# A change to a kernel

A Trainium2 kernel in Tile for eight cores. Each change is traced through the code before it is run; then its result is given, and at the end why.

## The inputs

From the reference program:

~~~python
kernel_name = 'mk_adaln_d1_jaxref_r4_0fc955'
~~~

The reference program's inputs, by name, type and shape, before any split over the cores:

~~~text
L0_attn_x: bfloat16 [2, 2048, 256]
L0_attn_ln_w: bfloat16 [256]
L0_attn_ln_b: bfloat16 [256]
L0_attn_f_W_in: bfloat16 [1024, 256]
L0_attn_f_W_conv: bfloat16 [512, 4]
L0_attn_f_b_conv: bfloat16 [512]
L0_attn_f_W_x: bfloat16 [48, 512]
L0_attn_f_W_dt: bfloat16 [512, 16]
L0_attn_f_b_dt: bfloat16 [512]
L0_attn_f_A_log: bfloat16 [512, 16]
L0_attn_f_D: bfloat16 [512]
L0_attn_f_W_out: bfloat16 [256, 512]
L0_attn_b_W_in: bfloat16 [1024, 256]
L0_attn_b_W_conv: bfloat16 [512, 4]
L0_attn_b_b_conv: bfloat16 [512]
L0_attn_b_W_x: bfloat16 [48, 512]
L0_attn_b_W_dt: bfloat16 [512, 16]
L0_attn_b_b_dt: bfloat16 [512]
L0_attn_b_A_log: bfloat16 [512, 16]
L0_attn_b_D: bfloat16 [512]
L0_attn_b_W_out: bfloat16 [256, 512]
L0_ffn_gate_w: bfloat16 [8, 256]
L0_ffn_w1: bfloat16 [8, 256, 256]
L0_ffn_b1: bfloat16 [8, 256]
L0_ffn_w2: bfloat16 [8, 256, 256]
L0_ffn_b2: bfloat16 [8, 256]
L0_ffn_w3: bfloat16 [8, 256, 256]
L0_ffn_b3: bfloat16 [8, 256]
L0_ffn_sw1: bfloat16 [512, 256]
L0_ffn_sw2: bfloat16 [512, 256]
L0_ffn_sw3: bfloat16 [256, 512]
L0_c: bfloat16 [2, 256]
L0_wmod: bfloat16 [256, 1536]
~~~

## The kernel

This version passes the check below.

~~~python
import contextlib
import numpy as np
import concourse.bass as bass
import concourse.tile as tile
from concourse import mybir
F32 = mybir.dt.float32
BF16 = mybir.dt.bfloat16
AF = mybir.ActivationFunctionType
ALU = mybir.AluOpType
T, D, DI, NS, R = 2048, 256, 512, 8, 16
CH = 512
NCH = T // CH
EPS = 1e-5
def input_shard_spec():
    return {}
def _core_tables():
    eye = np.eye(128, dtype=np.float32)
    rev = eye[::-1].copy()
    tab = np.zeros((8, 128, 3 * 128 + 4), np.float32)
    for pid in range(8):
        dr, nh = (pid // 2) % 2, pid % 2
        tab[pid, :, 0:128] = rev if dr else eye
        tab[pid, :, 128:256] = eye * (1 - dr)
        tab[pid, :, 256:384] = eye * dr
        tab[pid, :, 384] = 1 - dr
        tab[pid, :, 385] = dr
        tab[pid, :, 386] = 1 - nh
    return tab
def kernel(tc, ins, outs):
    nc = tc.nc
    out = outs[0]
    xf = ins["L0_attn_x"][:, :, :].rearrange("b t d -> (b t) d")
    P = lambda d, n: ins["L0_attn_%s_%s" % (d, n)]
    G = lambda n: ins["L0_ffn_" + n]
    pid = nc.sync.partition_id()
    b_own = pid // 4
    dr = (pid // 2) % 2
    nh = pid % 2
    pid_v = nc.scalar.partition_id()
    dr_v = (pid_v // 2) % 2
    tab = nc.inline_tensor(_core_tables(), name="core_tab")
    eye_rev = np.concatenate([np.eye(128, dtype=np.float32), np.eye(128, dtype=np.float32)[::-1]], axis=1)
    cst = nc.inline_tensor(np.ascontiguousarray(eye_rev), name="eye_rev")
    ET = mybir.EngineType
    with contextlib.ExitStack() as es:
        cp = es.enter_context(tc.tile_pool(name="const", bufs=1))
        wk = es.enter_context(tc.tile_pool(name="work", bufs=2, reuse_waits="tile"))
        dp = es.enter_context(tc.tile_pool(name="dram", bufs=2, space=bass.MemoryType.DRAM))
        pm = es.enter_context(tc.tile_pool(name="pm", bufs=4, space=bass.MemoryType.PSUM))
        pb = es.enter_context(tc.tile_pool(name="pb", bufs=3, space=bass.MemoryType.PSUM))
        py = es.enter_context(tc.tile_pool(name="py", bufs=1, space=bass.MemoryType.PSUM))
        es.enter_context(tc.manual_schedule(engines={ET.PE, ET.Activation, ET.DVE, ET.Pool, ET.SP}))
        pro = tc.tile_pool(name="pro", bufs=1)
        pp = pro.__enter__()
        wide = [False]
        cnt = [0]
        def mm():
            if wide[0]:
                cnt[0] += 1
                if cnt[0] % 2:
                    return pb.tile([128, 512], F32, name="pd", tag="pd")
            return pm.tile([128, 512], F32, name="mm", tag="mm")
        xts = {}
        def load_x(c):
            xt = xts[c] = wk.tile([128, 4, 256], BF16, name="xt")
            for j in range(4):
                i = c * 4 + j
                off = b_own * T + i * 128 + dr * (1920 - 256 * i)
                nc.sync.dma_start(out=xt[:, j, :], in_=xf[bass.ds(off, 128), :])
        load_x(0)
        cT = pp.tile([128, 2, 3], BF16, name="cT")
        c_in = ins["L0_c"]
        for k in range(2):
            nc.scalar.dma_start(out=cT[:, k, 0:2], in_=c_in[:, k * 128:(k + 1) * 128].rearrange("b p -> p b"))
            nc.sync.dma_start(out=cT[:, k, 2:3], in_=c_in[bass.ds(b_own, 1), k * 128:(k + 1) * 128].rearrange("b p -> p b"))
        sel_f = pp.tile([128, 388], F32, name="sel_f")
        nc.sync.dma_start(out=sel_f[:], in_=tab[bass.ds(pid, 1), :, :].rearrange("o p f -> (o p) f"))
        wmod = pp.tile([128, 2, 1536], BF16, name="wmod")
        wm_in = ins["L0_wmod"][:, :].rearrange("(k p) f -> p k f", p=128)
        nc.scalar.dma_start(out=wmod[:, :, 0:512], in_=wm_in[:, :, 0:512])
        NV = 4 + 1 + 1 + 1 + NS
        vv, win, wxp, wdt, wou = {}, {}, {}, {}, {}
        r = lambda ap: ap.rearrange("(k p) f -> p k f", p=128)
        r1 = lambda ap: ap.rearrange("(k p o) -> p k o", p=128, o=1)
        for d in "fb":
            vv[d] = pp.tile([128, 4, NV], BF16, name="vec_" + d)
            win[d] = pp.tile([128, 8, 256], BF16, name="win_" + d)
            nc.scalar.dma_start(out=vv[d][:, :, 0:4], in_=r(P(d, "W_conv")[:, :]))
            nc.sync.dma_start(out=win[d][:, 0:4, :], in_=P(d, "W_in")[0:512, :].rearrange("(k p) f -> p k f", p=128))
        lnw = pp.tile([128, 2, 2], BF16, name="lnw")
        for i, n in enumerate(("ln_w", "ln_b")):
            nc.gpsimd.dma_start(out=lnw[:, :, i:i + 1], in_=ins["L0_attn_" + n][:].rearrange("(k p o) -> p k o", p=128, o=1))
        for d in "fb":
            t = vv[d]
            nc.gpsimd.dma_start(out=t[:, :, 4:5], in_=r1(P(d, "b_conv")[:]))
            wxp[d] = pp.tile([32, 512], BF16, name="wxp_" + d)
            nc.sync.dma_start(out=wxp[d][0:16, :], in_=P(d, "W_x")[0:16, :])
            nc.sync.dma_start(out=wxp[d][16:24, :], in_=P(d, "W_x")[bass.ds(nh * NS + 32, NS), :])
            nc.sync.dma_start(out=wxp[d][24:32, :], in_=P(d, "W_x")[bass.ds(nh * NS + 16, NS), :])
        for d in "fb":
            t = vv[d]
            wdt[d] = pp.tile([128, 4, 16], BF16, name="wdt_" + d)
            nc.gpsimd.dma_start(out=wdt[d][:], in_=P(d, "W_dt")[:, :].rearrange("(k p) f -> p k f", p=128))
            nc.sync.dma_start(out=t[:, :, 5:6], in_=r1(P(d, "b_dt")[:]))
            nc.sync.dma_start(out=t[:, :, 6:7], in_=r1(P(d, "D")[:]))
            nc.sync.dma_start(out=t[:, :, 7:7 + NS], in_=r(P(d, "A_log")[:, bass.ds(nh * NS, NS)]))
            wou[d] = pp.tile([128, 2, 512], BF16, name="wou_" + d)
        nc.sync.dma_start(out=wmod[:, :, 512:1536], in_=wm_in[:, :, 512:1536])
        for d in "fb":
            nc.sync.dma_start(out=win[d][:, 4:8, :], in_=P(d, "W_in")[512:1024, :].rearrange("(k p) f -> p k f", p=128))
        load_x(1)
        for d in "fb":
            nc.sync.dma_start(out=wou[d][:], in_=P(d, "W_out")[:, :].rearrange("(k p) f -> p k f", p=128))
        sel = pp.tile([128, 384], BF16, name="sel")
        perm_t = cp.tile([128, 128], BF16, name="perm")
        perm, S0, S1 = perm_t[:], sel[:, 128:256], sel[:, 256:384]
        m0, m1, h0 = sel_f[:, 384:385], sel_f[:, 385:386], sel_f[:, 386:387]
        er = cp.tile([128, 256], BF16, name="er")
        eye, rev = er[:, 0:128], er[:, 128:256]
        mhalf = cp.tile([128, 4], F32, name="mhalf")
        ones = ones_k = cp.tile([128, 512], BF16, name="ones")
        nc.vector.memset(ones[:], 1.0)
        warm = py.tile([128, 512], F32, name="warm", tag="yp")
        def warm_pe(n):
            for _ in range(n):
                nc.tensor.matmul(warm[:], ones[:, 0:128], ones[:], start=True, stop=True)
        warm_pe(12)
        nc.gpsimd.memset(mhalf[:], -0.5)
        nc.gpsimd.affine_select(eye, ones[:, 0:128], pattern=[[1, 128]], compare_op=ALU.is_equal, fill=0.0, base=0, channel_multiplier=-1)
        nc.gpsimd.affine_select(rev, ones[:, 0:128], pattern=[[1, 128]], compare_op=ALU.is_equal, fill=0.0, base=-127, channel_multiplier=1)
        cS = cp.tile([128, 2, 3], BF16, name="cS")
        nc.scalar.activation(cS[:], cT[:], AF.Silu)
        ps = mm()
        for k in range(2):
            nc.tensor.matmul(ps[:], cS[:, k, 2:3].to_broadcast([128, 128]), wmod[:, k, 0:512], start=(k == 0), stop=(k == 1))
        sa_o = cp.tile([128, 256], F32, name="sa_o")
        ca_o = cp.tile([128, 256], F32, name="ca_o")
        nc.scalar.activation(ca_o[:], ps[:, 256:512], AF.Identity, bias=1.0)
        nc.scalar.copy(sa_o[:], ps[:, 0:256])
        def ln_stats(src, n, tagp):
            st = wk.tile([128, n, 6], F32, name="st", tag="st" + tagp)
            mv = wk.tile([128, n, 2], F32, name="mv", tag="mv" + tagp)
            for j in range(n):
                nc.vector.bn_stats(st[:, j, :], src[:, j, :])
                nc.vector.bn_aggr(mv[:, j, :], st[:, j, :])
            ve = wk.tile([128, n], F32, name="ve", tag="ve" + tagp)
            rs = wk.tile([128, n], F32, name="rs", tag="rs" + tagp)
            nc.gpsimd.tensor_scalar(ve[:], mv[:, :, 1], EPS, None, op0=ALU.add)
            nc.gpsimd.tensor_tensor(rs[:], ve[:], mhalf[:, 0:n], op=ALU.pow)
            return mv, rs
        def ln_norm(dst, src, mv, rs, n, act=False):
            if act:
                nb = wk.tile([128, n], F32, name="nb")
                nc.gpsimd.tensor_tensor(nb[:], mv[:, :, 0], rs[:], op=ALU.mult)
                nc.gpsimd.tensor_scalar(nb[:], nb[:], -1.0, None, op0=ALU.mult)
                yield
                yield
                for j in range(n):
                    nc.scalar.activation(dst[:, j, :], src[:, j, :], AF.Identity, scale=rs[:, j:j + 1], bias=nb[:, j:j + 1])
                return
            for j in range(n):
                nc.vector.tensor_scalar(dst[:, j, :], src[:, j, :], mv[:, j, 0:1], rs[:, j:j + 1], op0=ALU.subtract, op1=ALU.mult)
        def bc4(t, n):
            return t[:].unsqueeze(1).to_broadcast([128, n, 256])
        vec = cp.tile([128, 4, NV], F32, name="vec")
        negA = cp.tile([128, 4, NS], F32, name="negA")
        dD = cp.tile([128, 4, 128], BF16, name="dD")
        lnwf = cp.tile([128, 2, 2], F32, name="lnwf")
        wxT = cp.tile([128, 2, 4, 512], BF16, name="wxT")
        wzT = cp.tile([128, 2, 512], BF16, name="wzT")
        wpT = cp.tile([128, 4, 136], BF16, name="wpT")
        wdT = cp.tile([128, 512], BF16, name="wdT")
        woT = cp.tile([128, 4, 256], BF16, name="woT")
        car = cp.tile([128, 4, NS], F32, name="car")
        snd = [cp.tile([128, 8, 256], BF16, name="snd%d" % i) for i in range(2)]
        def prep_conv():
            nc.vector.tensor_scalar(vec[:, :, 0:4], vv["f"][:, :, 0:4], m0, None, op0=ALU.mult)
            nc.vector.scalar_tensor_tensor(vec[:, :, 0:4], vv["b"][:, :, 0:4], m1, vec[:, :, 0:4], op0=ALU.mult, op1=ALU.add)
            nc.vector.tensor_copy(lnwf[:], lnw[:])
            dg = {}
            for j in range(4):
                for d in "fb":
                    t = pp.tile([128, 4, 128], BF16, name="dg_%s%d" % (d, j))
                    for k in range(4):
                        if j < 2:
                            nc.vector.tensor_scalar(t[:, k, :], S0 if d == "f" else S1, vec[:, k, j:j + 1], None, op0=ALU.mult)
                        else:
                            nc.scalar.mul(t[:, k, :], S0 if d == "f" else S1, vec[:, k, j:j + 1])
                    dg[d, j] = t
            def go():
                for j in range(4):
                    for i in range(2):
                        ps = mm()
                        for k in range(4):
                            for s, d in enumerate("fb"):
                                nc.tensor.matmul(ps[:, k * 128:(k + 1) * 128], win[d][:, k, i * 128:(i + 1) * 128], dg[d, j][:, k, :], start=(s == 0), stop=(s == 1))
                        if i:
                            nc.vector.tensor_copy(wxT[:, i, j, :], ps[:])
                        else:
                            nc.scalar.copy(wxT[:, i, j, :], ps[:])
            return go
        def prep_rest():
            nc.vector.tensor_scalar(vec[:, :, 4:NV], vv["f"][:, :, 4:NV], m0, None, op0=ALU.mult)
            nc.vector.scalar_tensor_tensor(vec[:, :, 4:NV], vv["b"][:, :, 4:NV], m1, vec[:, :, 4:NV], op0=ALU.mult, op1=ALU.add)
            ps = mm()
            for k in range(4):
                for s, d in enumerate("fb"):
                    nc.tensor.matmul(ps[:, k * 32:(k + 1) * 32], wxp[d][:, k * 128:(k + 1) * 128], (S0, S1)[s][0:32, 0:32], start=(s == 0), stop=(s == 1))
            nc.gpsimd.memset(wpT[:], 0.0)
            nc.vector.tensor_copy(wpT[:, :, 0:24], ps[:, 0:128].rearrange("p (k f) -> p k f", k=4)[:, :, 0:24])
            nc.vector.tensor_copy(wpT[:, :, 128:136], ps[:, 0:128].rearrange("p (k f) -> p k f", k=4)[:, :, 24:32])
            ps = mm()
            for k in range(4):
                for s, d in enumerate("fb"):
                    nc.tensor.matmul(ps[0:16, k * 128:(k + 1) * 128], wdt[d][:, k, :], (S0, S1)[s], start=(s == 0), stop=(s == 1))
            nc.gpsimd.memset(wdT[:], 0.0)
            nc.vector.tensor_copy(wdT[0:16, :], ps[0:16, :])
        def prep_z():
            for i in range(2):
                ps = mm()
                for k in range(4):
                    for s, d in enumerate("fb"):
                        nc.tensor.matmul(ps[:, k * 128:(k + 1) * 128], win[d][:, 4 + k, i * 128:(i + 1) * 128], (S0, S1)[s], start=(s == 0), stop=(s == 1))
                nc.scalar.copy(wzT[:, i, :], ps[:])
                yield
        def prep_out():
            Dh = cp.tile([128, 4, 1], F32, name="Dh")
            nc.gpsimd.tensor_scalar(Dh[:], vec[:, :, 6:7], h0, None, op0=ALU.mult)
            for k in range(4):
                nc.gpsimd.tensor_scalar(dD[:, k, :], eye, Dh[:, k, :], None, op0=ALU.mult)
        def prep_wo():
            for k in range(4):
                ps = mm()
                for i in range(2):
                    for s, d in enumerate("fb"):
                        nc.tensor.matmul(ps[:, i * 128:(i + 1) * 128], wou[d][:, i, k * 128:(k + 1) * 128], (S0, S1)[s], start=(s == 0), stop=(s == 1))
                nc.scalar.copy(woT[:, k, :], ps[:, 0:256])
                yield
        xnTs, fr = {}, {}
        def lnpart(c):
            xt = xts[c]
            hn = wk.tile([128, 4, 256], BF16, name="hn", bufs=1)
            h_ = wk.tile([128, 4, 256], BF16, name="h_", bufs=1)
            xnT = xnTs[c] = wk.tile([128, 2, 3 + CH], BF16, name="xnT", bufs=3)
            if c == 0:
                nc.gpsimd.memset(xnT[:, :, 0:3], 0.0)
            else:
                nc.gpsimd.tensor_copy(xnT[:, :, 0:3], xnTs[c - 1][:, :, CH:CH + 3])
            mv, rs = ln_stats(xt, 4, "a")
            yield
            yield "D"
            if c > 0:
                yield
            if c == 0:
                for j in range(4):
                    hf = wk.tile([128, 2, 256], F32, name="hf", bufs=1)[:, 0, :]
                    nc.vector.scalar_tensor_tensor(hf, xt[:, j, :], mv[:, j, 0:1], ca_o[:], op0=ALU.subtract, op1=ALU.mult)
                    nc.vector.scalar_tensor_tensor(h_[:, j, :], hf, rs[:, j:j + 1], sa_o[:], op0=ALU.mult, op1=ALU.add)
            else:
                yield from ln_norm(hn, xt, mv, rs, 4, act=True)
                yield
                for j in range(0, 4, 2):
                    hf = wk.tile([128, 2, 256], F32, name="hf", bufs=1)
                    nc.gpsimd.tensor_tensor(hf[:], hn[:, j:j + 2, :], bc4(ca_o, 2), op=ALU.mult)
                    yield
                    nc.gpsimd.tensor_tensor(h_[:, j:j + 2, :], hf[:], bc4(sa_o, 2), op=ALU.add)
                    yield
                yield
                yield
            mv, rs = ln_stats(h_, 4, "b")
            yield
            yield
            yield from ln_norm(hn, h_, mv, rs, 4, act=c > 0)
            yield
            for k in range(2):
                ps = mm()
                for j in range(4):
                    nc.tensor.matmul(ps[:, j * 128:(j + 1) * 128], hn[:, j, k * 128:(k + 1) * 128], perm, start=True, stop=True)
                nc.scalar.activation(xnT[:, k, 3:3 + CH], ps[:], AF.Identity, scale=lnwf[:, k, 0:1], bias=lnwf[:, k, 1:2])
                yield
        def front(c):
            f = fr[c] = {}
            xnT = xnTs[c]
            xc = f["xc"] = wk.tile([128, 4, CH], BF16, name="xc")
            sz = f["sz"] = wk.tile([128, 4, CH], BF16, name="sz")
            dt = f["dt"] = wk.tile([128, 4, CH], BF16, name="dt")
            dtu = wk.tile([128, 4, CH], BF16, name="dtu", bufs=1)
            uT = f["uT"] = wk.tile([128, 4, 512], BF16, name="uT")
            Cb = f["Cb"] = wk.tile([128, 8, CH], BF16, name="Cb")
            dbc = wk.tile([128, CH], BF16, name="dbc", bufs=1)
            BT = wk.tile([128, 32], BF16, name="BT")
            bcd = dp.tile([8, CH], BF16, name="bcd")
            dB = f["dB"] = []
            pxc = {}
            def conv(k, q):
                if q == 0:
                    pxc[k] = mm()
                for i in range(2):
                    nc.tensor.matmul(pxc[k][:], wxT[:, i, q, k * 128:(k + 1) * 128], xnT[:, i, q:q + CH], start=(q == 0 and i == 0), stop=(q == 3 and i == 1))
            def silu_x(k):
                nc.scalar.activation(xc[:, k, :], pxc.pop(k)[:], AF.Silu, bias=vec[:, k, 4:5])
            def zmm(k):
                ps = pxc[4 + k] = mm()
                for i in range(2):
                    nc.tensor.matmul(ps[:], wzT[:, i, k * 128:(k + 1) * 128], xnT[:, i, 3:3 + CH], start=(i == 0), stop=(i == 1))
            def silu_z(k):
                ps = pxc.pop(4 + k)
                nc.scalar.activation(sz[:, k, :], ps[:], AF.Silu)
            def xproj():
                ps = pxc["x"] = mm()
                for k in range(4):
                    nc.tensor.matmul(ps[:], wpT[:, k, 0:128], xc[:, k, :], start=(k == 0), stop=(k == 3))
            def xevac():
                nc.vector.tensor_copy(dbc[:], pxc.pop("x")[:])
                nc.sync.dma_start(out=bcd[:], in_=dbc[16:24, :])
                for g in range(2):
                    nc.sync.dma_start(out=Cb[:, g * 4:g * 4 + 4, :], in_=bcd[g * 4:g * 4 + 4, :].unsqueeze(0).to_broadcast([128, 4, CH]))
            def bproj():
                ps = pxc["b"] = mm()
                for j in range(4):
                    for k in range(4):
                        nc.tensor.matmul(ps[:, j * 8:(j + 1) * 8], xc[:, k, j * 128:(j + 1) * 128], wpT[:, k, 128:136], start=(k == 0), stop=(k == 3))
            def bevac():
                nc.vector.tensor_copy(BT[:], pxc.pop("b")[:, 0:32])
            def diag(j):
                t = wk.tile([128, NS, 128], BF16, name="diag", bufs=8)
                nc.gpsimd.affine_select(t[:], BT[:, j * 8:(j + 1) * 8].unsqueeze(2).to_broadcast([128, NS, 128]), pattern=[[0, NS], [1, 128]], compare_op=ALU.is_equal, fill=0.0, base=0, channel_multiplier=-1)
                dB.append(t)
            def dtproj(k):
                ps = mm()
                nc.tensor.matmul(ps[:], wdT[:, k * 128:(k + 1) * 128], dbc[:], start=True, stop=True)
                nc.scalar.activation(dt[:, k, :], ps[:], AF.Softplus, bias=vec[:, k, 5:6])
            def u(k, eng):
                eng.tensor_tensor(dtu[:, k, :], dt[:, k, :], xc[:, k, :], op=ALU.mult)
            def uTk(k):
                ps = mm()
                for j in range(4):
                    nc.tensor.matmul(ps[:, j * 128:(j + 1) * 128], dtu[:, k, j * 128:(j + 1) * 128], eye, start=True, stop=True)
                nc.scalar.copy(uT[:, :, k * 128:(k + 1) * 128], ps[:].rearrange("p (j f) -> p j f", j=4))
            if c == 0:
                for k in range(4):
                    for q in range(4):
                        conv(k, q)
                    silu_x(k)
                xproj()
                bproj()
                xevac()
                bevac()
                for j in range(4):
                    diag(j)
                for k in range(4):
                    dtproj(k)
                u(0, nc.vector)
                uTk(0)
                f["dt_ok"], f["uT_ok"] = True, 3
                yield "go"
                for k in range(1, 4):
                    u(k, nc.vector)
                    uTk(k)
                    yield
                yield "hold"
                for k in range(0, 4, 2):
                    zmm(k)
                    zmm(k + 1)
                    yield
                    silu_z(k)
                    silu_z(k + 1)
                yield "free"
                return
            for k in range(3):
                for q in range(4):
                    conv(k, q)
                    yield
            yield "hold"
            for k in range(3):
                silu_x(k)
            conv(3, 0)
            conv(3, 1)
            yield
            conv(3, 2)
            conv(3, 3)
            zmm(0)
            yield
            silu_x(3)
            silu_z(0)
            zmm(1)
            zmm(2)
            yield
            silu_z(1)
            silu_z(2)
            zmm(3)
            xproj()
            yield
            silu_z(3)
            bproj()
            xevac()
            yield
            bevac()
            for k in range(4):
                dtproj(k)
            f["dt_ok"] = True
            yield "free"
            for k in range(4):
                u(k, nc.gpsimd)
                yield
                diag(k)
                if k > 0:
                    uTk(k - 1)
                yield
            f["uT_ok"] = 2
            yield
            uTk(3)
            f["uT_ok"] = 3
            yield
        def run(g):
            for _ in g:
                pass
        modf = cp.tile([128, 2, 2, 256], F32, name="modf")
        modb = cp.tile([128, 4, 2, 256], BF16, name="modb")
        modr = {}
        for b in range(2):
            for i, n in enumerate(("ca", "cb")):
                modr[n, b] = modf[:, i, b, :]
            for i, n in enumerate(("sa", "ga", "sb", "gb")):
                modr[n, b] = modb[:, i, b, :]
        def mods():
            mrow = pp.tile([2, 6, 256], F32, name="mrow")
            mrb = pp.tile([2, 6, 256], BF16, name="mrb")
            for f in range(3):
                ps = mm()
                for k in range(2):
                    nc.tensor.matmul(ps[0:2, :], cS[:, k, 0:2], wmod[:, k, f * 512:(f + 1) * 512], start=(k == 0), stop=(k == 1))
                for i in range(2):
                    m = 2 * f + i
                    nc.scalar.activation(mrow[:, m, :], ps[0:2, i * 256:(i + 1) * 256], AF.Identity, bias=1.0 if m in (1, 4) else 0.0)
                yield
            g_ = mrow[:, 2:6:3, :]
            t1 = pp.tile([2, 2, 256], F32, name="t1")
            t2 = pp.tile([2, 2, 256], F32, name="t2")
            nc.vector.tensor_scalar(t1[:], g_, 0.0, 2.0, op0=ALU.is_ge, op1=ALU.mult)
            nc.vector.tensor_scalar(t1[:], t1[:], 1.0, None, op0=ALU.subtract)
            nc.vector.tensor_tensor(t2[:], g_, t1[:], op=ALU.mult)
            nc.vector.scalar_tensor_tensor(g_, t2[:], 0.25, t1[:], op0=ALU.max, op1=ALU.mult)
            yield
            nc.scalar.copy(mrb[:], mrow[:])
            mdf = dp.tile([2, 6, 256], F32, name="mdf")
            mdb = dp.tile([2, 6, 256], BF16, name="mdb")
            nc.sync.dma_start(out=mdf[:], in_=mrow[:])
            nc.sync.dma_start(out=mdb[:], in_=mrb[:])
            for i, m in enumerate((1, 4)):
                nc.sync.dma_start(out=modf[:, i, :, :], in_=mdf[:, m, :].unsqueeze(0).to_broadcast([128, 2, 256]))
            for i, m in enumerate((0, 2, 3, 5)):
                nc.sync.dma_start(out=modb[:, i, :, :], in_=mdb[:, m, :].unsqueeze(0).to_broadcast([128, 2, 256]))
            yield
        g0 = lnpart(0)
        while next(g0) != "D":
            pass
        nc.vector.tensor_copy(sel[:], sel_f[:, 0:384])
        nc.vector.tensor_copy(perm, sel_f[:, 0:128])
        pc = prep_conv()
        next(g0)
        pc()
        run(g0)
        prep_rest()
        g0 = front(0)
        l1 = lnpart(1)
        next(l1)
        next(l1)
        next(l1)
        for v in g0:
            if v == "go":
                break
        nc.scalar.activation(negA[:], vec[:, :, 7:7 + NS], AF.Exp)
        nc.vector.tensor_scalar(negA[:], negA[:], -1.0, None, op0=ALU.mult)
        prep_out()
        ffw, K = {}, {}
        def ffn_loads(fp):
            for n in ("w1", "w3", "w2"):
                ffw[n] = fp.tile([128, 2, 2048], BF16, name=n + "T")
                nc.sync.dma_start_transpose(out=ffw[n][:], in_=G(n)[:, :, :].rearrange("e r c -> (e r) c"))
            for n in ("sw1", "sw2"):
                ffw[n] = fp.tile([128, 2, 512], BF16, name=n + "T")
                nc.sync.dma_start_transpose(out=ffw[n][:], in_=G(n)[:, :])
            ffw["sw3"] = fp.tile([128, 4, 256], BF16, name="sw3T")
            nc.sync.dma_start_transpose(out=ffw["sw3"][:], in_=G("sw3")[:, :])
            K["b3d"] = fp.tile([128, 8, 256], BF16, name="b3d")
            nc.gpsimd.memset(K["b3d"][:], 0.0)
            K["e"] = fp.tile([128, 2, 8], F32, name="ebase")
            nc.gpsimd.memset(K["e"][:], float(np.e))
            K["msk"] = fp.tile([128, 2, 128], BF16, name="msk")
            nc.gpsimd.memset(K["msk"][:], 0.0)
            K["wgt"] = fp.tile([128, 2, 128], BF16, name="wgt")
            nc.gpsimd.memset(K["wgt"][:], 0.0)
            for e in range(8):
                nc.sync.dma_start(out=K["b3d"][e:e + 1, e, :], in_=G("b3")[e:e + 1, :])
            for rd in range(2):
                xd = K["xd", rd] = fp.tile([128, 2, 256], BF16, name="xd%d" % rd)
                for b in range(2):
                    if rd == 0:
                        off = b * T + 512 + pid * 128
                    else:
                        off = b * T + pid * 128 + b_own * 1024
                    nc.sync.dma_start(out=xd[:, b, :], in_=xf[bass.ds(off, 128), :])
        def ffn_prep(fp):
            bn = wk.tile([128, 4, 256], BF16, name="bn", tag="h_", bufs=1)
            for i, n in enumerate(("b1", "b2", "gate_w")):
                nc.sync.dma_start(out=bn[0:8, i, :], in_=G(n)[:, :])
            for _ in range(4):
                yield
            ps = mm()
            for i in range(3):
                for k in range(2):
                    nc.tensor.matmul(ps[:, (2 * i + k) * 8:(2 * i + k + 1) * 8], bn[0:8, i, k * 128:(k + 1) * 128], eye[0:8, 0:8], start=True, stop=True)
            K["b12"] = fp.tile([128, 4, 8], F32, name="b12")
            K["gwT"] = fp.tile([128, 2, 8], BF16, name="gwT")
            nc.scalar.copy(K["b12"][:], ps[:, 0:32].rearrange("p (k e) -> p k e", k=4))
            nc.scalar.copy(K["gwT"][:], ps[:, 32:48].rearrange("p (k e) -> p k e", k=2))
            yield
            for rd in range(2):
                xd = K["xd", rd]
                h1 = K["h1", rd] = fp.tile([128, 2, 256], F32, name="h1_%d" % rd)
                mv, rs = ln_stats(xd, 2, "f")
                yield
                yield
                yield
                yield from ln_norm(h1, xd, mv, rs, 2)
                yield
                for b in range(2):
                    nc.gpsimd.tensor_tensor(h1[:, b, :], h1[:, b, :], modr["ca", b], op=ALU.mult)
                    nc.gpsimd.tensor_tensor(h1[:, b, :], h1[:, b, :], modr["sa", b], op=ALU.add)
                    yield
        ALLC = [list(range(8))]
        def a2a(fp, rd):
            rcv = fp.tile([128, 8, 256], BF16, name="rcv", tag="rcv")
            with tc.collective(replica_groups=ALLC, shared_outs=[rcv[:]], sems=1) as cc:
                (rs_,) = cc.sems
                inc = cc.remote_dma_broadcast_einops(rcv[:], snd[rd][:], remote_sem=rs_, rearrange="R p S c -> S p R c")
                cc.wait_inc(rs_, inc, acquire=[rcv[:]])
            return rcv
        def ffn(fp, rd, rcv):
            xd, h1 = K["xd", rd], K["h1", rd]
            x1 = wk.tile([128, 2, 256], F32, name="x1", tag="hf", bufs=1)
            h2 = fp.tile([128, 2, 256], BF16, name="h2")
            for b in range(2):
                ps = mm()
                for i in range(4):
                    nc.tensor.matmul(ps[:, 0:256], rev if i >= 2 else eye, rcv[:, 4 * b + i, :], start=(i == 0), stop=(i == 3))
                nc.vector.scalar_tensor_tensor(h1[:, b, :], ps[:, 0:256], 0.5, h1[:, b, :], op0=ALU.mult, op1=ALU.add)
                nc.vector.tensor_tensor(h1[:, b, :], h1[:, b, :], modr["ga", b], op=ALU.mult)
                nc.vector.tensor_tensor(x1[:, b, :], xd[:, b, :], h1[:, b, :], op=ALU.add)
                yield
            mv, rs = ln_stats(x1, 2, "f")
            yield
            yield
            yield from ln_norm(h1, x1, mv, rs, 2)
            for b in range(2):
                nc.vector.tensor_tensor(h1[:, b, :], h1[:, b, :], modr["cb", b], op=ALU.mult)
                nc.vector.tensor_tensor(h2[:, b, :], h1[:, b, :], modr["sb", b], op=ALU.add)
            yield
            h2T = fp.tile([128, 2, 256], BF16, name="h2T")
            ps = mm()
            for k in range(2):
                for b in range(2):
                    nc.tensor.matmul(ps[:, k * 256 + b * 128:k * 256 + (b + 1) * 128], h2[:, b, k * 128:(k + 1) * 128], eye, start=True, stop=True)
            nc.scalar.copy(h2T[:], ps[:].rearrange("p (k t) -> p k t", k=2))
            yield
            gz = wk.tile([128, 4, 256], BF16, name="gz", tag="hn", bufs=1)
            xpb = wk.tile([128, 4, 512], BF16, name="xpb", tag="uT")
            spend = []
            def shared_mm(k):
                ps = mm()
                for h, n in enumerate(("sw1", "sw2")):
                    for i in range(2):
                        nc.tensor.matmul(ps[:, h * 256:(h + 1) * 256], ffw[n][:, i, k * 128:(k + 1) * 128], h2T[:, i, :], start=(i == 0), stop=(i == 1))
                spend.append((k, ps))
            def shared_act():
                for k, ps in spend:
                    s1 = fp.tile([128, 256], BF16, name="s1", bufs=2)
                    nc.scalar.activation(s1[:], ps[:, 0:256], AF.Silu)
                    nc.vector.tensor_tensor(gz[:, k, :], ps[:, 256:512], s1[:], op=ALU.mult)
                spend.clear()
            lg = fp.tile([128, 2, 8], F32, name="lg")
            ps = mm()
            for b in range(2):
                for k in range(2):
                    nc.tensor.matmul(ps[:, b * 8:(b + 1) * 8], h2T[:, k, b * 128:(b + 1) * 128], K["gwT"][:, k, :], start=(k == 0), stop=(k == 1))
            nc.vector.tensor_copy(lg[:], ps[:, 0:16].rearrange("p (g e) -> p g e", g=2))
            yield
            mx = fp.tile([128, 2, 8], F32, name="mx")
            ex = fp.tile([128, 2, 8], F32, name="ex")
            msk = K["msk"]
            wgt = K["wgt"]
            sm = fp.tile([128, 2], F32, name="sm")
            if rd:
                for k in range(2):
                    shared_mm(k)
                hot = mm()
                for _ in range(10):
                    nc.tensor.matmul(hot[:], eye, ones_k[:], start=True, stop=True)
            for b in range(2):
                nc.vector.max(mx[:, b, :], lg[:, b, :])
            for b in range(2):
                nc.vector.tensor_scalar(ex[:, b, :], lg[:, b, :], mx[:, b, 0:1], None, op0=ALU.subtract)
                nc.vector.tensor_scalar(msk[:, b, 0:8], lg[:, b, :], mx[:, b, 1:2], None, op0=ALU.is_ge)
            nc.gpsimd.tensor_tensor(ex[:], K["e"][:], ex[:], op=ALU.pow)
            yield
            yield
            nc.vector.tensor_reduce(sm[:], ex[:], axis=mybir.AxisListType.X, op=ALU.add)
            nc.vector.reciprocal(sm[:], sm[:])
            for b in range(2):
                nc.vector.scalar_tensor_tensor(wgt[:, b, 0:8], ex[:, b, :], sm[:, b:b + 1], msk[:, b, 0:8], op0=ALU.mult, op1=ALU.mult)
            mskT = fp.tile([128, 256], BF16, name="mskT")
            ps = mm()
            for b in range(2):
                nc.tensor.matmul(ps[:, b * 128:(b + 1) * 128], msk[:, b, :], eye, start=True, stop=True)
            nc.vector.tensor_copy(mskT[:], ps[:, 0:256])
            xsb = [wk.tile([128, 4, 512], BF16, name="xsb", tag="xc") for _ in range(1 + rd)]
            hsb = wk.tile([128, 4, 512], BF16, name="hsb", tag="sz")
            v4 = lambda t, i: t[:, i % 4, :].rearrange("p (m t) -> p m t", m=2)
            xsl = lambda e: v4(xsb[e // 4 if rd else 0], e)
            if not rd:
                wrow = dp.tile([8, 256], BF16, name="wrow")
                wT = fp.tile([8, 256], BF16, name="wT")
                ps = mm()
                for b in range(2):
                    nc.tensor.matmul(ps[:, b * 128:(b + 1) * 128], wgt[:, b, :], eye, start=True, stop=True)
                nc.vector.tensor_copy(wT[:], ps[0:8, 0:256])
                nc.sync.dma_start(out=wrow[:], in_=wT[:])
                wbc = wk.tile([128, 8, 256], BF16, name="wbc", tag="dt")
                nc.sync.dma_start(out=wbc[:], in_=wrow[:].unsqueeze(0).to_broadcast([128, 8, 256]))
            def scale(e):
                if rd:
                    wb = mm()
                    for b in range(2):
                        nc.tensor.matmul(wb[:, b * 128:(b + 1) * 128], wgt[:, b, e:e + 1].to_broadcast([128, 128]), eye, start=True, stop=True)
                    nc.vector.tensor_tensor(xsl(e), wb[:, 0:256].unsqueeze(1).to_broadcast([128, 2, 256]), h2T[:], op=ALU.mult)
                else:
                    nc.gpsimd.tensor_tensor(xsl(e), wbc[:, e, :].unsqueeze(1).to_broadcast([128, 2, 256]), h2T[:], op=ALU.mult)
            def up(e):
                xs, hs = xsl(e), v4(hsb, e)
                ps = mm()
                for m in range(2):
                    for i in range(2):
                        nc.tensor.matmul(ps[:, m * 256:(m + 1) * 256], ffw["w1"][:, i, e * 256 + m * 128:e * 256 + (m + 1) * 128], xs[:, i, :], start=(i == 0), stop=(i == 1))
                    nc.scalar.activation(hs[:, m, :], ps[:, m * 256:(m + 1) * 256], AF.Silu, bias=K["b12"][:, m, e:e + 1])
            def down(e):
                xs, hs = xsl(e), v4(hsb, e)
                p2 = mm()
                x2 = v4(xpb, e % 2)
                for m in range(2):
                    o2 = p2[:, m * 256:(m + 1) * 256]
                    for i in range(2):
                        nc.tensor.matmul(o2, ffw["w2"][:, i, e * 256 + m * 128:e * 256 + (m + 1) * 128], hs[:, i, :], start=(i == 0), stop=(i == 1))
                    nc.scalar.activation(x2[:, m, :], o2, AF.Identity, bias=K["b12"][:, 2 + m, e:e + 1])
                p3 = mm()
                for m in range(2):
                    o3 = p3[:, m * 256:(m + 1) * 256]
                    nc.tensor.matmul(o3, K["b3d"][:, e, m * 128:(m + 1) * 128], mskT[:], start=True, stop=False)
                    for i in range(2):
                        nc.tensor.matmul(o3, ffw["w3"][:, i, e * 256 + m * 128:e * 256 + (m + 1) * 128], xs[:, i, :], start=False, stop=(i == 1))
                pr = xpb[:, 2 + e % 2, :]
                if rd:
                    nc.vector.tensor_tensor(pr, p3[:], xpb[:, e % 2, :], op=ALU.mult)
                else:
                    x3 = wk.tile([128, CH], BF16, name="x3", tag="dbc", bufs=1)
                    nc.scalar.copy(x3[:], p3[:])
                    nc.gpsimd.tensor_tensor(pr, x3[:], xpb[:, e % 2, :], op=ALU.mult)
                return pr
            def acc(e, pr):
                nc.tensor.matmul(yacc[:], eye, pr, start=(e == 0), stop=False)
            yacc = (py if rd else pm).tile([128, 512], F32, name="yacc", tag="yp" if rd else "mm")
            last = []
            def step(e):
                pr = down(e)
                if last:
                    acc(*last.pop())
                last.append((e, pr))
            if rd:
                yield "experts"
                shared_act()
                for k in range(2, 4):
                    shared_mm(k)
                for e in range(3):
                    scale(e)
                shared_act()
                up(0)
                for e in range(8):
                    if e + 3 < 8:
                        scale(e + 3)
                    if e + 1 < 8:
                        up(e + 1)
                    step(e)
            else:
                for _ in range(3):
                    yield
                for e in range(4):
                    scale(e)
                    yield
                yield "hold"
                shared_mm(0)
                shared_mm(1)
                yield
                shared_act()
                shared_mm(2)
                shared_mm(3)
                yield
                shared_act()
                for e in range(4):
                    up(e)
                    if e == 1:
                        yield
                yield "free"
                for e in range(4):
                    step(e)
                    scale(e + 4)
                    yield
                yield "hold"
                for e in range(4, 8):
                    up(e)
                    if e == 5:
                        yield
                yield "free"
                for e in range(4, 8):
                    step(e)
                    yield
            last = last[0]
            for m in range(2):
                for k in range(4):
                    nc.tensor.matmul(yacc[:, m * 256:(m + 1) * 256], ffw["sw3"][:, k, m * 128:(m + 1) * 128], gz[:, k, :], start=False, stop=False)
            e, pr = last
            nc.tensor.matmul(yacc[:], eye, pr, start=False, stop=True)
            yo = wk.tile([128, 4, 256], BF16, name="yo", tag="h_", bufs=1)
            yT = yo[:, 0:2, :].rearrange("p a b -> p (a b)")
            ot = yo[:, 2:4, :]
            nc.scalar.copy(yT, yacc[:])
            yield
            for b in range(2):
                ps = mm()
                for m in range(2):
                    nc.tensor.matmul(ps[:, m * 128:(m + 1) * 128], yT[:, m * 256 + b * 128:m * 256 + (b + 1) * 128], eye, start=True, stop=True)
                nc.vector.tensor_tensor(h1[:, b, :], ps[:, 0:256], modr["gb", b], op=ALU.mult)
                nc.vector.tensor_tensor(ot[:, b, :], h1[:, b, :], x1[:, b, :], op=ALU.add)
            yield
            every = dp.tile([8, 128, 512], BF16, name="every")
            ev = every[:]
            with tc.collective(replica_groups=ALLC, shared_outs=[ev], sems=1) as cc:
                (rs_,) = cc.sems
                inc = cc.remote_dma_broadcast_einops(ev, ot.rearrange("p g c -> p (g c)"), remote_sem=rs_, repeat="R p c -> S R p c")
                cc.wait_inc(rs_, inc, acquire=[ev])
            for b in range(2):
                o = lambda a, n: out[b, a:a + n, :].rearrange("(s p) c -> s p c", p=128)
                ee = every[:, :, b * 256:(b + 1) * 256]
                q = nc.sync if rd == 0 else (nc.sync, nc.scalar)[b]
                if rd == 0:
                    q.dma_start(out=o(512, 512), in_=ee[0:4])
                    q.dma_start(out=o(1024, 512), in_=ee[4:8])
                else:
                    q.dma_start(out=o(0, 512), in_=ee[0:4])
                    q.dma_start(out=o(1536, 512), in_=ee[4:8])
        def out_proj(c, yg):
            for j in range(4):
                i = c * 4 + j
                ps = mm()
                for k in range(4):
                    nc.tensor.matmul(ps[:, 0:256], yg[:, k, j * 128:(j + 1) * 128], woT[:, k, :], start=(k == 0), stop=(k == 3))
                rd = 0 if 4 <= i < 12 else 1
                s = (i - 4) if rd == 0 else (i if i < 4 else i - 8)
                slot = s + dr_v * (7 - 2 * s)
                nc.scalar.copy(snd[rd][:, bass.ds(slot, 1), :], ps[:, 0:256].unsqueeze(1))
                if j % 2:
                    yield
        fpx = {}
        def background(c):
            if c == 0:
                load_x(2)
                yield from l1
                yield from front(1)
            elif c < NCH - 1:
                yield from front(c + 1)
            else:
                for _ in range(9):
                    yield
                rcv = a2a(fpx["p"], 0)
                for _ in range(4):
                    yield
                yield "two"
                yield from ffn(fpx["p"], 0, rcv)
        def side(c):
            if c == 0:
                yield from prep_z()
                yield from g0
                yield from mods()
                yield from prep_wo()
                pro.__exit__(None, None, None)
                fpx["p"] = es.enter_context(tc.tile_pool(name="ffn", bufs=1, reuse_waits="tile"))
                ffn_loads(fpx["p"])
                yield from lnpart(2)
                return
            for _ in range(7):
                yield
            yield from out_proj(c - 1, ygs[c - 1])
            if c == 1:
                load_x(3)
                for _ in range(3):
                    yield
                yield from lnpart(3)
            if c == 2:
                yield from ffn_prep(fpx["p"])
        NU = NCH * 32
        LE, LD = 8, 2
        pds, dAs, hhs, yps, ygs = {}, {}, {}, {}, {}
        todo = []
        def unit(u):
            return u // 32, (u // 8) % 4, u % 8
        def emit_exp(u):
            c, k, n = unit(u)
            dA = dAs[u] = wk.tile([128, CH], F32, name="dA", bufs=LE + 1)
            nc.scalar.activation(dA[:], fr[c]["dt"][:, k, :], AF.Exp, scale=negA[:, k, n:n + 1])
        def emit_dB(u):
            c, k, n = unit(u)
            pd = pds[u] = pb.tile([128, CH], F32, name="pd", tag="pd")
            for j in range(4):
                nc.tensor.matmul(pd[:, j * 128:(j + 1) * 128], fr[c]["uT"][:, j, k * 128:(k + 1) * 128], fr[c]["dB"][j][:, n, :], start=True, stop=True)
        def emit_scan(u):
            c, k, n = unit(u)
            if n % 2 == 0:
                hhs[u // 2] = wk.tile([128, 2, CH], BF16, name="hh", bufs=4)
            hh = hhs[u // 2]
            init = 0.0 if c == 0 else car[:, k, n:n + 1]
            nc.vector.tensor_tensor_scan(hh[:, n % 2, :], dAs.pop(u)[:], pds.pop(u)[:], initial=init, op0=ALU.mult, op1=ALU.add)
            if n % 2:
                on_dve = c < NCH - 1 and k % 2 == 1 and n == 7
                hc = wk.tile([128, 2, CH], BF16, name="hc", bufs=3)
                (nc.vector if on_dve else nc.gpsimd).tensor_tensor(hc[:], hh[:], fr[c]["Cb"][:, n - 1:n + 1, :], op=ALU.mult)
                if c < NCH - 1:
                    nc.scalar.copy(car[:, k, n - 1:n + 1], hh[:, :, CH - 1])
                todo.append((u + 5, "acc", u, hc))
        def emit_due(u):
            while todo and todo[0][0] <= u:
                _, kind, v, t = todo.pop(0)
                c, k, n = unit(v)
                if kind == "acc":
                    if n == 1:
                        yps[c, k] = py.tile([128, CH], F32, name="yp", tag="yp")
                        nc.tensor.matmul(yps[c, k][:], dD[:, k, :], fr[c]["xc"][:, k, :], start=True, stop=False)
                    for q in range(2):
                        nc.tensor.matmul(yps[c, k][:], eye, t[:, q, :], start=False, stop=(n == 7 and q == 1))
                    if n == 7:
                        todo.insert(0, (u + 1, "gate", v, None))
                else:
                    if k == 0:
                        ygs[c] = wk.tile([128, 4, CH], BF16, name="yg", bufs=1)
                    nc.vector.tensor_tensor(ygs[c][:, k, :], yps[c, k][:], fr[c]["sz"][:, k, :], op=ALU.mult)
        nexp = [0]
        hold = [False]
        bgs = [None]
        two = [False]
        def advance(g):
            v = next(g, None)
            if v == "hold":
                hold[0] = True
            elif v == "free":
                hold[0] = False
            elif v == "two":
                two[0] = True
        def ready(c, key, v):
            return fr.get(c, {}).get(key, -1) >= v
        def need(c, key, v):
            while not ready(c, key, v):
                advance(bgs[0])
        def exps(u):
            n = 0
            while nexp[0] < NU and (nexp[0] <= u or (not hold[0] and n < 2 and nexp[0] <= u + LE and ready(nexp[0] // 32, "dt_ok", 1))):
                need(nexp[0] // 32, "dt_ok", 1)
                emit_exp(nexp[0])
                nexp[0] += 1
                n += 1
        for u in range(3):
            emit_exp(u)
            nexp[0] += 1
        for u in range(LD):
            emit_dB(u)
        bg = sd = iter(())
        for u in range(NU):
            c = u // 32
            if u % 32 == 0:
                run(bg)
                run(sd)
                hold[0] = False
                bg, sd = background(c), side(c)
                bgs[0] = bg
            exps(u + 1)
            if u + LD < NU:
                need((u + LD) // 32, "uT_ok", unit(u + LD)[1])
                emit_dB(u + LD)
            emit_scan(u)
            emit_due(u)
            advance(bg)
            if two[0] and u % 2:
                advance(bg)
            advance(sd)
        u = NU
        while todo:
            emit_due(u)
            u += 1
        wide[0] = True
        def tail():
            yield from out_proj(NCH - 1, ygs[NCH - 1])
            rcv = a2a(fpx["p"], 1)
            for _ in range(8):
                yield
            yield from ffn(fpx["p"], 1, rcv)
        tl = tail()
        live = True
        while live:
            v = next(tl, None)
            if v == "experts":
                break
            live = next(bg, "end") != "end"
        run(bg)
        run(tl)
~~~

## The check

Each version is built for the chip and then run in the instruction-level simulator with its race detector on. The run must end, and the outputs must be finite and agree with the reference within bounds. A version can fail by a data race, a semaphore race, a deadlock, NaN or inf, wrong values, a read of memory that it has not written, or a refusal by the build. The simulator fills memory that was never written with NaN and refuses most reads of bytes that still belong to an earlier tile. Tile gives a tile its slot at its first write; tiles of one tag take their slots in the order in which the code first writes them, while other ready work may be reordered; a deadlock over slots is found when the kernel is built.

## Change 1, to the kernel above

~~~diff
--- before.py
+++ after.py
@@ -464,9 +464,8 @@
         prep_rest()
         g0 = front(0)
         l1 = lnpart(1)
-        next(l1)
-        next(l1)
-        next(l1)
+        for _ in range(10):
+            next(l1)
         for v in g0:
             if v == "go":
                 break
@@ -539,7 +538,16 @@
             return rcv
         def ffn(fp, rd, rcv):
             xd, h1 = K["xd", rd], K["h1", rd]
-            x1 = wk.tile([128, 2, 256], F32, name="x1", tag="hf", bufs=1)
+            if rd:
+                x1 = wk.tile([128, 2, 256], F32, name="x1", tag="xt")
+                keep = wk.tile([128, 4, 256], BF16, name="keep", tag="xt")
+                h2T, mskT = keep[:, 0:2, :], keep[:, 2, :]
+                gz = wk.tile([128, 4, 512], BF16, name="gz", tag="dtu", bufs=1)[:, :, 0:256]
+            else:
+                x1 = wk.tile([128, 2, 256], F32, name="x1", tag="hf", bufs=1)
+                h2T = fp.tile([128, 2, 256], BF16, name="h2T")
+                mskT = fp.tile([128, 256], BF16, name="mskT")
+                gz = wk.tile([128, 4, 256], BF16, name="gz", tag="hn", bufs=1)
             h2 = fp.tile([128, 2, 256], BF16, name="h2")
             for b in range(2):
                 ps = mm()
@@ -557,14 +565,12 @@
                 nc.vector.tensor_tensor(h1[:, b, :], h1[:, b, :], modr["cb", b], op=ALU.mult)
                 nc.vector.tensor_tensor(h2[:, b, :], h1[:, b, :], modr["sb", b], op=ALU.add)
             yield
-            h2T = fp.tile([128, 2, 256], BF16, name="h2T")
             ps = mm()
             for k in range(2):
                 for b in range(2):
                     nc.tensor.matmul(ps[:, k * 256 + b * 128:k * 256 + (b + 1) * 128], h2[:, b, k * 128:(k + 1) * 128], eye, start=True, stop=True)
-            nc.scalar.copy(h2T[:], ps[:].rearrange("p (k t) -> p k t", k=2))
-            yield
-            gz = wk.tile([128, 4, 256], BF16, name="gz", tag="hn", bufs=1)
+            nc.scalar.copy(h2T if rd else h2T[:], ps[:].rearrange("p (k t) -> p k t", k=2))
+            yield
             xpb = wk.tile([128, 4, 512], BF16, name="xpb", tag="uT")
             spend = []
             def shared_mm(k):
@@ -609,11 +615,12 @@
             nc.vector.reciprocal(sm[:], sm[:])
             for b in range(2):
                 nc.vector.scalar_tensor_tensor(wgt[:, b, 0:8], ex[:, b, :], sm[:, b:b + 1], msk[:, b, 0:8], op0=ALU.mult, op1=ALU.mult)
-            mskT = fp.tile([128, 256], BF16, name="mskT")
             ps = mm()
             for b in range(2):
                 nc.tensor.matmul(ps[:, b * 128:(b + 1) * 128], msk[:, b, :], eye, start=True, stop=True)
-            nc.vector.tensor_copy(mskT[:], ps[:, 0:256])
+            nc.vector.tensor_copy(mskT if rd else mskT[:], ps[:, 0:256])
+            if rd:
+                yield "experts"
             xsb = [wk.tile([128, 4, 512], BF16, name="xsb", tag="xc") for _ in range(1 + rd)]
             hsb = wk.tile([128, 4, 512], BF16, name="hsb", tag="sz")
             v4 = lambda t, i: t[:, i % 4, :].rearrange("p (m t) -> p m t", m=2)
@@ -633,15 +640,16 @@
                     wb = mm()
                     for b in range(2):
                         nc.tensor.matmul(wb[:, b * 128:(b + 1) * 128], wgt[:, b, e:e + 1].to_broadcast([128, 128]), eye, start=True, stop=True)
-                    nc.vector.tensor_tensor(xsl(e), wb[:, 0:256].unsqueeze(1).to_broadcast([128, 2, 256]), h2T[:], op=ALU.mult)
+                    nc.vector.tensor_tensor(xsl(e), wb[:, 0:256].unsqueeze(1).to_broadcast([128, 2, 256]), h2T if rd else h2T[:], op=ALU.mult)
                 else:
-                    nc.gpsimd.tensor_tensor(xsl(e), wbc[:, e, :].unsqueeze(1).to_broadcast([128, 2, 256]), h2T[:], op=ALU.mult)
+                    nc.gpsimd.tensor_tensor(xsl(e), wbc[:, e, :].unsqueeze(1).to_broadcast([128, 2, 256]), h2T if rd else h2T[:], op=ALU.mult)
             def up(e):
                 xs, hs = xsl(e), v4(hsb, e)
                 ps = mm()
                 for m in range(2):
                     for i in range(2):
                         nc.tensor.matmul(ps[:, m * 256:(m + 1) * 256], ffw["w1"][:, i, e * 256 + m * 128:e * 256 + (m + 1) * 128], xs[:, i, :], start=(i == 0), stop=(i == 1))
+                for m in range(2):
                     nc.scalar.activation(hs[:, m, :], ps[:, m * 256:(m + 1) * 256], AF.Silu, bias=K["b12"][:, m, e:e + 1])
             def down(e):
                 xs, hs = xsl(e), v4(hsb, e)
@@ -651,11 +659,12 @@
                     o2 = p2[:, m * 256:(m + 1) * 256]
                     for i in range(2):
                         nc.tensor.matmul(o2, ffw["w2"][:, i, e * 256 + m * 128:e * 256 + (m + 1) * 128], hs[:, i, :], start=(i == 0), stop=(i == 1))
-                    nc.scalar.activation(x2[:, m, :], o2, AF.Identity, bias=K["b12"][:, 2 + m, e:e + 1])
+                for m in range(2):
+                    nc.scalar.activation(x2[:, m, :], p2[:, m * 256:(m + 1) * 256], AF.Identity, bias=K["b12"][:, 2 + m, e:e + 1])
                 p3 = mm()
                 for m in range(2):
                     o3 = p3[:, m * 256:(m + 1) * 256]
-                    nc.tensor.matmul(o3, K["b3d"][:, e, m * 128:(m + 1) * 128], mskT[:], start=True, stop=False)
+                    nc.tensor.matmul(o3, K["b3d"][:, e, m * 128:(m + 1) * 128], mskT if rd else mskT[:], start=True, stop=False)
                     for i in range(2):
                         nc.tensor.matmul(o3, ffw["w3"][:, i, e * 256 + m * 128:e * 256 + (m + 1) * 128], xs[:, i, :], start=False, stop=(i == 1))
                 pr = xpb[:, 2 + e % 2, :]
@@ -676,7 +685,6 @@
                     acc(*last.pop())
                 last.append((e, pr))
             if rd:
-                yield "experts"
                 shared_act()
                 for k in range(2, 4):
                     shared_mm(k)
@@ -829,7 +837,7 @@
             init = 0.0 if c == 0 else car[:, k, n:n + 1]
             nc.vector.tensor_tensor_scan(hh[:, n % 2, :], dAs.pop(u)[:], pds.pop(u)[:], initial=init, op0=ALU.mult, op1=ALU.add)
             if n % 2:
-                on_dve = c < NCH - 1 and k % 2 == 1 and n == 7
+                on_dve = (c < NCH - 1 and k % 2 == 1 and n == 7) or u >= NU - 4
                 hc = wk.tile([128, 2, CH], BF16, name="hc", bufs=3)
                 (nc.vector if on_dve else nc.gpsimd).tensor_tensor(hc[:], hh[:], fr[c]["Cb"][:, n - 1:n + 1, :], op=ALU.mult)
                 if c < NCH - 1:
@@ -895,6 +903,8 @@
                 emit_dB(u + LD)
             emit_scan(u)
             emit_due(u)
+            if u >= NU - 6:
+                continue
             advance(bg)
             if two[0] and u % 2:
                 advance(bg)
~~~

### Trace

1. Hunks in order.
 - `l1` (`lnpart(1)`) is advanced 10 times instead of 3 before `front(0)` is run.
 - In `ffn` with `rd=1`, `x1` moves from tag `hf` to `xt`. A new `keep` (tag `xt`) supplies `h2T` and `mskT`, and `gz` moves to tag `dtu`. With `rd=0` the old tags stay, with the tile() calls earlier.
 - `h2T`/`mskT` uses become `... if rd else ...[:]`.
 - `yield "experts"` moves up, before the `xsb` tiles.
 - `up` and `down` issue both matmul groups, then both activations.
 - `on_dve` also covers `u >= NU - 4`.
 - The main loop skips `advance(bg)` and `advance(sd)` for `u >= NU - 6`.

2. Early `l1`. For c=1 the yields are: 1 after stats, 2 "D", 3, 4 and 5 in `ln_norm`, 6, 7 to 10 in the two `hf` rounds, 11, 12, 13 and 14 after stats b, 15 and 16, 17, then 18 and 19 with one `mm()` each. Ten calls stop after the second `h_` add.
 - Do the reads exist? `xt(1)` was loaded by `load_x(1)`, and `ca_o`/`sa_o` were written before `g0`. `xnTs[0]` is complete because `run(g0)` precedes.
 - Tags `hn`, `h_`, `hf` have one slot each. All readers in `lnpart(0)` were issued by `run(g0)`, so no slot waits on later code. Closed.

3. The rest of `l1` now takes u=0..8, so `front(1)` begins at u=9 instead of 16. It needs `wzT` (`prep_z`, u=0 and 1) and `xnT(1)` (u=8); both come first.
 - `dtu` and `dbc` have one buffer. `front(0)` issues its last `uTk(3)` at u=4, while `front(1)` writes `dbc` at about u=27 and `dtu` after that.
 - `sz(0)` is first written at u=7, `sz(1)` at u=24, so tag order holds.

4. Does the earlier conv exhaust `pm` (4 banks)? Convs start at u=9, 13 and 17 and stay open until u=22. Beside them come `mods` (u=9 to 11) and `prep_wo` (u=14 to 17), each one tile evacuated at once by ACT. At u=17 there are three open convs plus one: four.
 - Strict rotation would hand conv1 the slot of conv0. The passing code meets this shape too: in chunk 1, conv0 and conv1 are open while `out_proj` takes two tiles and conv2 follows. Passing there requires slots to be taken from whichever are free.
 - At u=7 and 8 `l1` takes one tile beside two open `zmm` tiles. The count fits.

5. The skip. With NU=128, bg advances for u=96..121. Nine yields (96 to 104), `a2a` and four yields (105 to 108), "two" at 109 plus one extra advance; then u=110..121 gives 6×1+6×2=18. So `ffn(0)` reaches its yield 19, with `hold` true and two `spend` PSUM tiles open.
 - Does a stuck `hold` starve the exponentials? `exps` still emits while `nexp[0] <= u`, so the scans are fed.
 - `sd` for c=3 finishes `out_proj(2)` at u=104, so the skip loses none of it.

6. The tail. bg has 34 yields and then the `every` exchange. Pass 1 issues two `out_proj` tiles, then bg runs `shared_act`, `up(0)` and `up(1)`. Passes 1..15 bring bg to yield 34; pass 16 ends it, issuing the exchange. Meanwhile tl does `out_proj` (2), `a2a(1)` at pass 3, `ffn(1)` yields 1 to 6 in passes 11 to 16. Before the change bg ended at pass 7, ahead of `ffn(1)`. So the question is which shared single slots `ffn(1)` touches in passes 11 to 16 while `ffn(0)` lives.
 - `x1`: `hf` is read by `ffn(0)` until its `ot` add at pass 15. A second `hf` writer at pass 11 would have stood on DVE ahead of its own release; the new `xt` tag avoids that.
 - `rcv`: `ffn(0)` read it last at its yield 2 (u=110), before pass 3.
 - `h2`: last read at yield 6, long before.
 - `h1` differs per `rd`; the stats tags have two slots, with earlier readers done.
 - `h2T`: `ffn(0)` reads its own through `scale(7)`; `ffn(1)` writes `keep` at pass 16.
 - `lg`, `mx`, `ex`, `msk`, `wgt` are written for `rd=1` only after the loop.

7. Slots for the new tags. `xt` has two buffers of 2048 bytes; `x1` is 2×256×4=2048 and `keep` 4×256×2=2048. `xt(2)` and `xt(3)` were last read in `lnpart(2)` and `lnpart(3)`, both run out by u=64 and u=96. First writes are `x1` then `keep`, and nobody takes a third. `gz` is 4096 bytes, as is `dtu`, whose last reader is `uTk(3)` of `front(3)`. There is no growth.
 - Is any unwritten part of `keep` read? `keep[:, 0:2]` is written whole by the copy and `keep[:, 2]` by the `mskT` copy; row 3 is never read. `gz` writes `[:, k, :]` for all four k before `sw3` reads.
 - Slicing a slice, as `h2T[:, i, :]`, matches `xs[:, i, :]` on a view.

8. "experts". Between the new and old place, with `rd=1`, stand only tile() calls and function definitions. No first write moves. The loop ends in pass 16 through `live`, then `run(bg)` and `run(tl)`, so "experts" is simply passed over.

9. PSUM during the tail: `wide` alternates `pb` and `pm`. At pass 1 two `spend` tiles are open, leaving two `pm` and three `pb`; ACT copies `out_proj` before `shared_act`, with PE work issued before both. Later `yacc` holds one `pm` tile, and every other tile's reader follows it directly.

10. `up`/`down`. The m=1 group's `start=True` falls in the bank already holding the finished m=0 sums. The Trainium skill's PSUM page says it clears bits, not data, so the later activations read intact columns; group m=0 no longer accumulates by then.

11. `on_dve` at u=125 and 127: `hh` and `Cb` are SBUF bf16, legal for DVE, after the scan. The `hc` slots come from u=119 and 121, whose PE reads are issued at u=124 and 126. No wait points forward.

12. Collectives keep their order, `a2a(0)`, `a2a(1)`, `every(0)`, `every(1)`, identically on all cores. The riskiest new access is `ffn(1)` writing `x1` while `ffn(0)` still holds its own; `tag="xt"`, with both slots idle since u=96, closes it. The forecast is a pass.

Verdict before the run: it passes the check (chance of passing: 84 in 100).

### Result

The version passed the check.

## Why change 1 passed

A near version deadlocked:

~~~text
concourse.bass_interp.DeadlockException: Deadlock detected!
Tile x1_3184 (needed by I-3193, InstTensorTensor from kernel.py::549) is waiting for a slot of tag 'hf' of pool 'work' (bufs=1); all of that tag's slots are held by x1_2713.
If the tiles on a line above must be live at the same time, raise bufs= for their tag or give some of them another tag.
Core 0, ins I-3217, InstTensorScalarPtr from kernel.py::547 deadlocked waiting for instruction I-3193, InstTensorTensor from kernel.py::549 to start in instruction I-3217
Core 0, ins I-3218, InstTensorTensor from kernel.py::548 deadlocked waiting for instruction I-3217, InstTensorScalarPtr from kernel.py::547 to complete in instruction I-3218
[cut]
~~~

From that version to this one (the hunks that bear on the fault; 5 others are left out):

~~~diff
--- before.py
+++ after.py
@@ -539,5 +539,14 @@
         def ffn(fp, rd, rcv):
             xd, h1 = K["xd", rd], K["h1", rd]
-            x1 = wk.tile([128, 2, 256], F32, name="x1", tag="hf", bufs=1)
+            if rd:
+                x1 = wk.tile([128, 2, 256], F32, name="x1", tag="xt")
+                keep = wk.tile([128, 4, 256], BF16, name="keep", tag="xt")
+                h2T, mskT = keep[:, 0:2, :], keep[:, 2, :]
+                gz = wk.tile([128, 4, 512], BF16, name="gz", tag="dtu", bufs=1)[:, :, 0:256]
+            else:
+                x1 = wk.tile([128, 2, 256], F32, name="x1", tag="hf", bufs=1)
+                h2T = fp.tile([128, 2, 256], BF16, name="h2T")
+                mskT = fp.tile([128, 256], BF16, name="mskT")
+                gz = wk.tile([128, 4, 256], BF16, name="gz", tag="hn", bufs=1)
             h2 = fp.tile([128, 2, 256], BF16, name="h2")
             for b in range(2):
~~~

The place most likely to break is the tail. The added `if u >= NU - 6: continue` leaves `ffn(0)` at its yield 19 when the main loop ends. Its generator then reaches the `ot` add, which reads `x1`, only at tail pass 15, while `ffn(1)` first writes its own `x1` at pass 11. Both writes and that read are on `nc.vector`.

With `tag="hf", bufs=1` for both, as in the near version, the second write needs a slot that is freed only by a read issued later on the same queue. The message shows that wait: `x1_3184`, needed by I-3193, waits on `hf`, "held by x1_2713", and I-3217 waits for I-3193 to start. The hunk header puts `def ffn` at line 539, so line 549, from which I-3193 comes, is the `x1` add; with the first tile `x1_2713` still held, it is the add of the `rd=1` pass. That deadlock is found while building.

Here `x1 = wk.tile([128, 2, 256], F32, name="x1", tag="xt")` takes a tag of two 2048-byte slots whose last readers, in `lnpart(2)` and `lnpart(3)`, are issued by u=64.

In the passing kernel the shared `hf` slot was safe because `advance(bg)` also ran for u=122 to 127. That brought `ffn(0)` to yield 28, so it finished at pass 7, ahead of pass 11. The deciding rule comes from the message and the code: a one-slot tag cannot hold two live tiles.

On a chip. No chip run of this version is shown, and a pass in the simulator leaves that open.

The trace in hindsight. The forecast was right. Step 6 decided it: it named the second `hf` writer at pass 11 ahead of its release at pass 15, which is the near version's deadlock.

Step 12: "both slots idle since u=96" dates it too late; `run(sd)` at u=32 finishes `lnpart(2)`, and `advance(sd)` brings `lnpart(3)` to its last yield at u=62, so the last readers are issued before u=64.

Step 3: "writes `dbc` at about u=27" is one unit late; `xevac` comes at u=26.

Step 9: "every other tile's reader follows it directly" is false for `rd=1`: `shared_mm(0)` and `shared_mm(1)` are read only after "experts", and `hot` has no reader.

Step 4 rests on an inference about slot choice in `pm`, drawn from the passing code. The pass settles the PSUM doubts of steps 4 and 9 as far as build and simulator go.

To carry over. When a change delays one of two interleaved generators that share a one-slot tag, recount at which pass the first issues its last read and the second its first write; if both sit on one engine whose written order `tc.manual_schedule` fixes and the write comes first, the build deadlocks, and another slot, a different tag, or the first generator again issuing its last read before that write cures it.
